# Two-layer causal transformer forward pass with rotary attention and feed-forward blocks

A Trainium2 kernel in raw Bass, and a series of changes to it. Each change is traced through the code, then its result is given.

The kernel runs two layers, each an attention part and a feed-forward part, as five engine programs in one block ordered by hand-placed semaphores. Attention first normalises and projects the rows, rotates queries and keys, and splits them into bf16 parts that `stack` transposes in PSUM and `store` copies into `QA` and `KA`. It then walks 4 groups of 4 heads in 40 steps each: `maxima` steps compute row maxima `LEAD` steps ahead of the `scores`, exponentials and `product` steps that use them, and `drive` rolls the middle groups into a `Fori` loop. PSUM banks 0 to 3 hold scores for the maxima, bank 6 accumulates the output, and banks 4, 5 and 7 turn among exponentials, transposed maxima and transposed outputs. `bank_free` gives the semaphore count of the last reader of a turning bank, and DMAs on the sync engine bring in each group's queries, keys and maxima.

## The inputs

The reference program's inputs, by name, type and shape:

~~~text
L0_attn_x: float32 [1, 2048, 128]
L0_attn_w_qkv: float32 [128, 384]
L0_attn_w_o: float32 [128, 128]
L0_attn_log_scale: float32 [16]
L0_ffn_w1: float32 [512, 128]
L0_ffn_b1: float32 [512]
L0_ffn_w2: float32 [128, 512]
L0_ffn_b2: float32 [128]
L1_attn_W_q: float32 [128, 128]
L1_attn_W_k: float32 [128, 128]
L1_attn_W_v: float32 [128, 128]
L1_attn_W_o: float32 [128, 128]
L1_ffn_w_gate: int32 [384, 128]
L1_ffn_w_up: int32 [384, 128]
L1_ffn_w_down: int32 [128, 384]
~~~

## The kernel

This version passes the check below. Parts that the changes do not touch are left out, as marked.

~~~python
from contextlib import ExitStack
import numpy as np
import concourse.bass as bass
from concourse import mybir
FP32, BF16, I32 = mybir.dt.float32, mybir.dt.bfloat16, mybir.dt.int32
ALU = mybir.AluOpType
ACT = mybir.ActivationFunctionType
AX = mybir.AxisListType
P = 128
T, D = 2048, 128
H, DH = 16, 8
NT = T // P
BLK = 512
TPB = BLK // P
NB = T // BLK
TPU = 2
NU = NT // TPU
HG = 4
NG = H // HG
ROWS = 64
MROW = 48
VW = 32
HID0, HID1 = 512, 384
C0, C1 = HID0 // P, HID1 // P
EPS = 1e-5
SCALE = float(DH) ** -0.5
NEG = -1e30
FIRST = [sum(TPB * (q + 1) for q in range(b)) for b in range(NB + 1)]
STEPS = FIRST[NB]
LEAD = 18
HEAD = STEPS - LEAD
LAG = 2
NSLOT = 16
S_BANKS, E_BANKS, O_BANK, X_BANK = 0, 4, 6, 7
AT_BANKS, WO_BANKS = (0, 1, 2, 4), (3, 3, 3, 5)
TURNING = (4, 5, 7)
def block_of(step):
    return max(b for b in range(NB) if FIRST[b] <= step)
def rope_frequencies():
    gamma = np.asarray((14.134725142, 21.022039639, 25.01085758, 30.424876126), np.float32)
    inv0 = np.float32(1.0) / (gamma / gamma[0])
    inv1 = np.float32(10000.0) ** (np.float32(-2.0) * np.arange(DH // 2, dtype=np.float32) / np.float32(DH))
    return [float(v) for v in inv0], [float(v) for v in inv1.astype(np.float32)]
def wait(eng, sem, value):
    eng.wait_ge(sem, value)
    eng.sem_inc(wait.passed, 1)
class Chain:
    def __init__(self, eng, sem):
        self.eng, self.sem, self.n = eng, sem, 0
    def __call__(self, ins):
        self.n += 1
        ins.then_inc(self.sem, 1)
        self.eng.wait_ge(self.sem, self.n)
    def mark(self, ins):
        self.n += 1
        ins.then_inc(self.sem, 1)
        return self.n
def build(nc, x_in, w_qkv, w_o0, log_scale, w1, b1, w2, b2, w_q, w_k, w_v, w_o1, w_gate, w_up, w_down, out):
    ctx = ExitStack()
    with ctx:
        def sb(name, shape, dt):
            return ctx.enter_context(nc.sbuf_tensor(name, shape, dt))
        def sem(name):
            return ctx.enter_context(nc.semaphore(name))
        X = sb("x_res", [P, NT, D], FP32)
        XN = sb("x_norm", [P, NT, D], FP32)
        ATT = XN
        VX = sb("v_all", [P, NT, H, DH + 1], FP32)
        QKA = sb("q_and_k_all", [P, 2, H // 2, T], BF16)
        QA, KA = QKA[:, 0], QKA[:, 1]
# ... lines 71 to 73 left out
        VG = sb("v_group", [P, NT, HG, VW], FP32)
        WORK = sb("work", [P, 11264], FP32)
        SIN = sb("sin", [P, 2, NT, H * DH // 2], FP32)
        COS = sb("cos", [P, 2, NT, H * DH // 2], FP32)
        WQKV = sb("w_qkv_sb", [P, 2, 3 * D], FP32)
        WO = sb("w_o_sb", [P, 2, D], FP32)
        W1T = sb("w1_t", [P, HID0], FP32)
        W2T = sb("w2_t", [P, C0, D], FP32)
        WGT = sb("w_gate_t", [P, HID1], FP32)
        WUT = sb("w_up_t", [P, HID1], FP32)
        WDT = sb("w_down_t", [P, C1, D], FP32)
        B1 = sb("b1_sb", [P, C0], FP32)
        B2 = sb("b2_sb", [P, D], FP32)
        IDF = sb("ident_f", [P, P], FP32)
        IDB = sb("ident_b", [P, P], BF16)
        CM = sb("causal_b", [P, P], BF16)
        STAT = sb("ln_stat", [P, NT, 6], FP32)
        MV = sb("ln_mv", [P, NT, 2], FP32)
        VAR = sb("ln_var", [P, NT], FP32)
        ROOT = sb("ln_root", [P, NT], FP32)
        RSTD = sb("ln_rstd", [P, NT], FP32)
        MX = sb("max_parts", [P, NB, TPB, HG], FP32)
        NM = sb("neg_max", [P, TPB * HG], FP32)
        NR = sb("neg_max_rest", [P, 2, TPB * HG], FP32)
        MP = sb("neg_max_bf", [P, TPB, HG, 3], BF16)
        MT = sb("neg_max_rows", [HG * 3, 2, BLK], BF16)
        RD = sb("o_recip", [P, TPB, HG], FP32)
        PS = ctx.enter_context(nc.psum_tensor("ps", [P, 8, 512], FP32))
        def bank(n):
            return PS[:, n, :]
        def bank_bf(n):
            return PS[:, n, :].bitcast(BF16)
        def work(at, n):
            return WORK[:, at:at + n]
        PR = WORK[:, 0:NSLOT * BLK].rearrange("p (s n) -> p s n", s=NSLOT)
        OT = work(NSLOT * BLK, BLK)
# ... lines 110 to 122 left out
        POSI = sb("positions_i", [P, NT], I32)
        POSF = sb("positions_f", [P, NT], FP32)
        TH0 = sb("angles_unscaled", [P, NT, DH // 2], FP32)
        ESC = sb("exp_log_scale", [P, H], FP32)
        AL = sb("mean_abs", [P, 2, C0], FP32)
        SG1, SG2 = SIN[:, 1].rearrange("p i m -> p (i m)")[:, 0:512], COS[:, 1].rearrange("p i m -> p (i m)")[:, 0:512]
        WI = [w.rearrange("p (c n) -> p c n", c=C1) for w in (WGT[:, :], WUT[:, :])] + [WDT[:, :, :]]
        TURNED = [[WQKV[:, 1, n * P:(n + 1) * P] for n in range(3)] + [WO[:, 1, :]],
# ... lines 131 to 147 left out
        def load_biases(act):
            act.dma_start(ESC[:, :], log_scale.rearrange("(a n) -> a n", a=1).broadcast_to([P, H])).then_inc(ld_b, 16)
            act.wait_ge(ld_b, 16)
            act.activation(ESC[:, :], ESC[:, :], ACT.Exp).then_inc(scale_ready, 1)
            act.dma_start(B1[:, :], b1.rearrange("(c p) -> p c", p=P), allow_slow_non_contiguous=True).then_inc(ld_b, 16)
            act.dma_start(B2[:, :], b2.rearrange("(a n) -> a n", a=1).broadcast_to([P, D])).then_inc(ld_b, 16)
# ... lines 154 to 182 left out
        def reduce_angles(dve, link, layer):
            th, k = (v[:, layer].rearrange("p i m -> p (i m)") for v in (SIN, COS))
            dve.wait_ge(turns_ready, layer + 1)
            c1 = 6.28125
            c2 = float(np.float32(np.round((2 * np.pi - c1) * 2 ** 21) / 2 ** 21))
            c3 = float(np.float32(2 * np.pi - c1 - c2))
            for c in (c1, c2, c3):
                link(dve.scalar_tensor_tensor(out=th, in0=k, scalar=-c, in1=th, op0=ALU.mult, op1=ALU.add))
            dve.tensor_scalar(th, th, 3.1415925, -3.1415925, ALU.min, ALU.max).then_inc(theta_ready, 1)
        def sines(act, layer):
            th, k = (v[:, layer].rearrange("p i m -> p (i m)") for v in (SIN, COS))
            act.wait_ge(theta_ready, layer + 1)
            act.activation(k, th, ACT.Sin, scale=0.5).then_inc(sin_ready, 1)
            act.activation(th, th, ACT.Sin).then_inc(sin_ready, 1)
# ... lines 197 to 229 left out
        def keep_weights(dve, n):
            dve.wait_ge(w_turned, n + 1)
            if n == 0:
                dve.tensor_copy(WQKV[:, 1, :], PS[:, 0, 0:3 * D])
                dve.tensor_copy(WO[:, 1, :], PS[:, 0, 3 * D:4 * D]).then_inc(w_kept, 1)
            else:
                dst = (W1T[:, :], W2T[:, :, :].rearrange("p c n -> p (c n)"), WGT[:, :], WUT[:, :],
                       WDT[:, :, :].rearrange("p c n -> p (c n)"))[n - 1]
                dve.tensor_copy(dst, PS[:, n % 4, 0:dst.shape[1]]).then_inc(w_kept, 1)
        def row_statistics(dve, link, blocks, var_ready, loaded=None):
            ts = slice(TPB * blocks[0], TPB * (blocks[-1] + 1))
            for b in blocks:
                if loaded:
                    dve.wait_ge(loaded[b], 16)
                for i in range(TPB * b, TPB * (b + 1)):
                    n = link.mark(dve.bn_stats(STAT[:, i, :], X[:, i, :]))
            dve.wait_ge(link.sem, n)
            for i in range(ts.start, ts.stop):
                m = link.mark(dve.bn_aggr(MV[:, i, :], STAT[:, i, :]))
            dve.wait_ge(link.sem, m)
            dve.tensor_scalar(VAR[:, ts], MV[:, ts, 1], EPS, None, ALU.add).then_inc(var_ready, 1)
        def root(act, n, blocks, var_ready, root_ready):
            ts = slice(TPB * blocks[0], TPB * (blocks[-1] + 1))
            act.wait_ge(var_ready, n)
            act.activation(ROOT[:, ts], VAR[:, ts], ACT.Sqrt).then_inc(root_ready, 1)
        def invert_roots(dve, link, n, blocks, root_ready):
            ts = slice(TPB * blocks[0], TPB * (blocks[-1] + 1))
            dve.wait_ge(root_ready, n)
            link(dve.reciprocal(RSTD[:, ts], ROOT[:, ts]))
            link(dve.tensor_tensor(ROOT[:, ts], RSTD[:, ts], RSTD[:, ts], ALU.mult))
            link(dve.tensor_tensor(ROOT[:, ts], ROOT[:, ts], VAR[:, ts], ALU.mult))
            link(dve.tensor_scalar(ROOT[:, ts], ROOT[:, ts], -0.5, 1.5, ALU.mult, ALU.add))
            link(dve.tensor_tensor(RSTD[:, ts], RSTD[:, ts], ROOT[:, ts], ALU.mult))
        def normalise_rows(dve, b):
            for i in range(TPB * b, TPB * (b + 1)):
                last = dve.tensor_scalar(XN[:, i, :], X[:, i, :], MV[:, i, 0:1], RSTD[:, i:i + 1],
                                         ALU.subtract, ALU.mult)
            return last
        def attention(layer):
            L = f"l{layer}_"
# ... lines 270 to 277 left out
            pv_done, o_kept, o_turned = sem(L + "pv_done"), sem(L + "o_kept"), sem(L + "o_turned")
            recip, o_ready, normed = sem(L + "recip"), normalised[layer], att_normed[layer]
            turned, kept = sem(L + "xn_turned"), sem(L + "xn_kept")
            qkv_ready, qk_kept, v_kept = sem(L + "qkv_ready"), sem(L + "qk_kept"), sem(L + "v_kept")
            chain, rotated, rest1, rest2 = sem(L + "op_chain"), sem(L + "rotated"), sem(L + "rest1"), sem(L + "rest2")
            high, mid, low, doubled = sem(L + "high"), sem(L + "mid"), sem(L + "low"), sem(L + "doubled")
            edge, stacked, stored = sem(L + "edge"), sem(L + "stacked"), sem(L + "stacks_stored")
            QK = work(0, NU * 512).rearrange("p (u t a n) -> p u t a n", u=NU, t=TPU, a=2)
            ROT = [work(4096 + 512 * n, 512) for n in range(2)]
            tmp = [work(5120 + 256 * n, 256).rearrange("p (a t m) -> p t a m", t=TPU, a=2) for n in range(4)]
            R1, R2 = work(6144, 512), work(6656, 512)
            ASM = [work(7168 + 2048 * n, 2048).bitcast(BF16).rearrange("p (a t h c) -> p a t h c", t=TPU, a=2, h=H)
                   for n in range(2)]
            XNV = VG[:, :, :, :].rearrange("p i j c -> p (i j c)")
            def rows_of(v):
                return v.rearrange("p (r d) -> p r d", d=DH)
            def asm_rows(u, n):
                return ASM[u % 2].rearrange("p a t h c -> p (a t h) c")[:, :, DH * n:DH * (n + 1)]
            def part(u, a, n):
                return ASM[u % 2][:, a].rearrange("p t h c -> p (t h) c")[:, :, DH * n:DH * (n + 1)]
            def words(u, a):
                return ASM[u % 2][:, a].rearrange("p t h c -> p (t h) c").bitcast(I32)\
                    .rearrange("p r (n w) -> p r n w", w=DH // 2)
            BESIDE = {2: range(0, 2), 3: range(2, 4), 4: range(4, 5), 5: range(5, 6), 6: range(6, 9), 7: range(9, 12)}
            BEHIND = range(12, LEAD)
            M_END = {FIRST[b + 1] - 1: b for b in range(NB)}
            PREPARE = 22
            TURN_WEIGHTS = {23: (0,), 28: (1, 2, 3), 29: (4, 5)}
            TURN_ATT, PROJECT_ATT = {31: 0, 33: 1, 35: 2}, {32: 0, 34: 1, 36: 2}
            M_TURN, O_TURN, O_KEEP = 1, 4, 2
            def max_step(t):
                b = block_of(t)
                c, q = divmod(t - FIRST[b], TPB)
                return b, c, q, (BLK if c < b else P * (q + 1))
            def exp_step(s):
                b = block_of(s)
                kt = s - FIRST[b]
                return b, kt, P * max(0, kt - TPB * b)
            def beside(g, s, nxt):
                return (g, s + LEAD) if s < HEAD else (nxt, s - HEAD) if nxt is not None else None
            def maxima_ended(g, s, nxt, ago):
                t = s + LEAD - ago
                who, t = (g, t) if t < STEPS else (nxt, t - STEPS)
                return (who, M_END[t]) if t in M_END and who is not None else None
            def block_ended(g, s, prev, ago):
                t = s - ago
                who, t = (g, t) if t >= 0 else (prev, t + STEPS)
                return (who, M_END[t]) if t in M_END and who is not None else None
            def drive(eng, step):
                for s in range(HEAD):
                    step(0, s, None, None)
                with eng.Fori(0, NG - 1) as g:
                    for s in range(HEAD, STEPS):
                        step(g, s, None, g + 1)
                    for s in range(HEAD):
                        step(g + 1, s, g, None)
                for s in range(HEAD, STEPS):
                    step(NG - 1, s, None, None)
            def wait_for(eng, sem, value):
                if not (isinstance(value, int) and value <= 0):
                    if eng.engine in (mybir.EngineType.Pool, mybir.EngineType.SP):
                        wait(eng, sem, value)
                    else:
                        eng.wait_ge(sem, value)
            USES = []
# ... lines 343 to 347 left out
            def turning_bank(s, kind, n):
                return TURNING[USES.index((s % STEPS, kind, n)) % len(TURNING)]
            def max_bank(g, b):
                at = FIRST[b + 1] - 1 - LEAD + M_TURN
                return X_BANK if isinstance(g, int) and g == 0 and at < 0 else turning_bank(at, "max", b)
            def out_bank(b):
                return turning_bank(FIRST[b + 1] - 1 + O_TURN, "out", b)
            def bank_free(g, s, kind, n, prev):
                at = USES.index((s, kind, n)) - len(TURNING)
                while True:
                    if at < 0 and prev is None:
                        return e_done, 0
                    s, kind, n = USES[at % len(USES)]
                    before = 0 if at >= 0 else -1
                    if kind == "exp":
                        return e_done, g * (4 * STEPS) + (before * 4 * STEPS + 4 * s + n + 1)
                    if kind == "max":
                        ahead = 1 if s >= HEAD + M_TURN else 0
                        if not (isinstance(g, int) and g + before + ahead == NG):
                            return m_kept, g * NB + ((before + ahead) * NB + n + 1)
                    if kind == "out":
                        behind = 1 if s < O_TURN else 0
                        if not (isinstance(g, int) and g + before - behind < 0):
                            return o_ready, g * NB + ((before - behind) * NB + n + 1)
                    at -= len(TURNING)
            def sync(sp):
                if layer == 0:
                    load_inputs(sp)
                def load_max(g, b):
                    cols = slice(BLK * b, BLK * (b + 1))
                    for j in range(HG):
                        rows = slice(ROWS * (j % 2), ROWS * (j % 2) + 32)
                        sp.dma_start(QK1[32 * j:32 * j + 32, :, cols],
                                     QKA[rows, :, bass.ds(g * 2 + j // 2, 1), cols].squeeze(2)).then_inc(p1_loaded[b], 16)
                def load_exp(g, b):
                    cols = slice(BLK * b, BLK * (b + 1))
                    for j in range(2):
                        rows = slice(ROWS * j, ROWS * (j + 1))
                        sp.dma_start(K2[rows, j:HG:2, cols], KA[rows, bass.ds(g * 2, 2), cols]).then_inc(p2_loaded[b], 16)
                    sp.dma_start(Q2[:, :, cols], QA[:, bass.ds(g * 2, 2), cols]).then_inc(p2_loaded[b], 16)
                def write_max(g, b):
                    wait_for(sp, m_kept, g * NB + (b + 1))
                    wait_for(sp, p2_loaded[b], g * 48 + 48)
                    for j in range(HG):
                        at = ROWS * (j % 2) + MROW
                        sp.dma_start(Q2[at:at + 3, j // 2, BLK * b:BLK * (b + 1)], MT[3 * j:3 * j + 3, b % 2, :])\
                          .then_inc(m_written[b], 16)
                for b in range(NB):
                    sp.wait_ge(stored, 8 * (b + 1))
                    load_max(0, b)
                    if b == NB - 1:
                        write_max(0, 0)
                    sp.wait_ge(zeroed, 1)
                    load_exp(0, b)
                write_max(0, 1)
                with sp.Fori(0, NG - 1) as g:
                    write_max(g, 2)
                    for b in range(NB):
                        wait_for(sp, s_full, g * (2 * STEPS) + 2 * (FIRST[NB - 1] + TPB * (b + 1)))
                        load_max(g + 1, b)
                    write_max(g, 3)
                    for b in range(NB):
                        wait_for(sp, e_full, g * (4 * STEPS) + 4 * (FIRST[NB - 1] + TPB * (b + 1)))
                        load_exp(g + 1, b)
                        if b < 2:
                            write_max(g + 1, b)
                write_max(NG - 1, 2)
                write_max(NG - 1, 3)
                for b in range(NB):
                    sp.wait_ge(p1_loaded[b], 64 * NG)
                    sp.wait_ge(p2_loaded[b], 48 * NG)
                    sp.wait_ge(m_written[b], 64 * NG)
            def tensor(pe):
                def maxima(g, t, pairs=(0, 1)):
                    b, c, q, w = max_step(t)
                    if t == FIRST[b] and 0 in pairs:
                        wait_for(pe, p1_loaded[b], g * 64 + 64)
                    at = P * (TPB * b + q)
                    for pair in pairs:
                        wait_for(pe, s_read, g * (2 * STEPS) + (2 * t + pair - 1))
                        for j in (2 * pair, 2 * pair + 1):
                            rows = slice(32 * j, 32 * j + 32)
                            last = pe.matmul(PS[:, S_BANKS + j, 0:w], QK1[rows, 0, at:at + P],
                                             QK1[rows, 1, BLK * c:BLK * c + w], start=True, stop=(c < b))
                        if c == b:
                            for j in (2 * pair, 2 * pair + 1):
                                last = pe.matmul(PS[:, S_BANKS + j, w - P:w], IDB[:, :], CM[:, :],
                                                 start=False, stop=True)
                        last.then_inc(s_full, 1)
                def turn_max(g, b, at=None):
                    wait_for(pe, mp_ready, g * NB + (b + 1))
                    if at is None:
                        wait_for(pe, m_kept, b)
                    else:
                        wait_for(pe, *bank_free(*at))
                    for q in range(TPB):
                        last = pe.transpose(bank_bf(max_bank(g, b))[0:3 * HG, q * P:(q + 1) * P],
                                            MP[:, q, :, :].rearrange("p j n -> p (j n)"), IDB[:, :])
                    last.then_inc(m_turned, 1)
                def scores(g, s, j, prev):
# ... lines 448 to 452 left out
                    pe.matmul(PS[:, turning_bank(s, "exp", j), 0:BLK - q0], K2[:, j, kt * P:(kt + 1) * P],
                              Q2[:, j // 2, BLK * b + q0:BLK * (b + 1)], start=True, stop=True).then_inc(e_full, 1)
                def product(g, s):
                    b, kt, q0 = exp_step(s)
                    if kt == 0:
                        wait_for(pe, o_kept, g * NB + b)
                        wait_for(pe, v_loaded, g * NB + (b + 1))
                    wait_for(pe, e_done, g * (4 * STEPS) + 4 * (s + 1))
                    if kt >= TPB * b:
                        wait_for(pe, masked, g * NT + (kt + 1))
# ... lines 463 to 466 left out
                    last.then_inc(pv_done, 1)
                def turn_output(g, b, at=None):
                    wait_for(pe, o_kept, g * NB + (b + 1))
                    if at is not None:
                        wait_for(pe, *bank_free(*at))
                    for q in range(TPB):
                        last = pe.transpose(PS[:, out_bank(b), q * P:(q + 1) * P], OT[:, q * P:(q + 1) * P], IDF[:, :])
                    last.then_inc(o_turned, 1)
                def lead(g, t):
                    maxima(g, t)
                    if t - M_TURN in M_END:
                        turn_max(g, M_END[t - M_TURN])
                def step(g, s, prev, nxt):
                    at = beside(g, s, nxt)
                    scores(g, s, 0, prev)
                    if at:
                        maxima(*at, (0,))
                    scores(g, s, 1, prev)
                    if s >= LAG:
                        product(g, s - LAG)
                    elif prev is not None:
                        product(prev, STEPS + s - LAG)
                    scores(g, s, 2, prev)
                    if at:
                        maxima(*at, (1,))
                    scores(g, s, 3, prev)
                    if who := maxima_ended(g, s, nxt, M_TURN):
                        turn_max(*who, (g, s, "max", who[1], prev))
                    if who := block_ended(g, s, prev, O_TURN):
                        turn_output(*who, (g, s, "out", who[1], prev))
                    if isinstance(g, int) and g == NG - 1 and s >= HEAD:
                        if s == PREPARE:
                            pe.wait_ge(s_read, NG * 2 * STEPS)
                        if layer == 0:
                            for n in TURN_WEIGHTS.get(s, ()):
                                turn_weights(pe, n)
                        if s in TURN_ATT:
                            pe.wait_ge(w_kept, len(TURNED))
                            turn_attention(pe, layer, TURN_ATT[s])
                        if s in PROJECT_ATT:
                            project_attention(pe, layer, PROJECT_ATT[s])
# ... lines 508 to 523 left out
                def stack(u):
# ... lines 525 to 527 left out
                    for f in range(4):
                        n = 4 * u + f
                        if n >= 3:
                            pe.wait_ge(stored, n - 2)
                        for k in range(4):
                            for t in range(TPU):
                                h = 8 * (f % 2) + 2 * k
                                last = pe.transpose(
                                    bank_bf(E_BANKS + n % 3)[:, (TPU * k + t) * P:(TPU * k + t + 1) * P],
                                    ASM[u % 2][:, f // 2, t, h:h + 2, :].rearrange("p h c -> p (h c)"), IDB[:, :])
                        last.then_inc(stacked, 1)
                pe.wait_ge(ident_ready, 3)
                turn(0)
# ... lines 541 to 549 left out
                    if u == 0:
                        for n in range(4, NU):
                            project(n)
                    stack(u)
                    for t in BESIDE.get(u, ()):
                        lead(0, t)
                for t in BEHIND:
                    lead(0, t)
                pe.wait_ge(stored, 4 * NU)
                pe.wait_ge(m_kept, 2)
                drive(pe, step)
                for s in range(STEPS - LAG, STEPS):
                    product(NG - 1, s)
                pe.wait_ge(o_ready, NG * NB - 1)
                pe.wait_ge(m_kept, NG * NB)
                turn_output(NG - 1, NB - 1)
            def vector(dve):
                def reduce(g, t):
# ... lines 568 to 570 left out
                    for pair in range(2):
                        wait_for(dve, s_full, g * (2 * STEPS) + (2 * t + pair + 1))
                        dve.tensor_reduce(MX[:, c, q, 2 * pair:2 * pair + 2],
                                          PS[:, S_BANKS + 2 * pair:S_BANKS + 2 * pair + 2, 0:w], AX.X, ALU.max)\
                           .then_inc(s_read, 1)
                    if t in M_END:
                        wait_for(dve, s_read, g * (2 * STEPS) + 2 * (t + 1))
                        wait_for(dve, mp_ready, g * NB + b)
                        dve.tensor_reduce(NM[:, :], MX[:, 0:b + 1, :, :].rearrange("p c q j -> p (q j) c"),
                                          AX.X, ALU.max, negate=True).then_inc(nm_ready, 1)
                def keep_max(g, b):
                    wait_for(dve, m_turned, g * NB + (b + 1))
                    before = g * 64 + (64 if b >= 2 else 0)
                    wait_for(dve, m_written[(b - 2) % NB], before)
                    dve.tensor_copy(MT[:, b % 2, :], bank_bf(max_bank(g, b))[0:3 * HG, 0:BLK]).then_inc(m_kept, 1)
                def normalise(g, b):
                    wait_for(dve, o_turned, g * NB + (b + 1))
                    o = bank(out_bank(b)).rearrange("p (q j c) -> p q j c", q=TPB, j=HG)
                    dve.reciprocal(RD[:, :, :], o[:, :, :, DH]).then_inc(recip, 1)
                    wait_for(dve, recip, g * NB + (b + 1))
                    dst = ATT[:, TPB * b:TPB * (b + 1), bass.ds(g * (HG * DH), HG * DH)]
                    dve.tensor_tensor(dst.rearrange("p q (j d) -> p q j d", d=DH), o[:, :, :, 0:DH],
                                      RD[:, :, :].unsqueeze(3).broadcast_to([P, TPB, HG, DH]), ALU.mult)\
                       .then_inc(o_ready, 1)
                def lead(g, t):
                    reduce(g, t)
                    if t - M_TURN in M_END:
                        keep_max(g, M_END[t - M_TURN])
                def step(g, s, prev, nxt):
                    if at := beside(g, s, nxt):
                        reduce(*at)
                    if at := maxima_ended(g, s, nxt, M_TURN):
                        keep_max(*at)
                    if at := block_ended(g, s, prev, O_TURN):
                        normalise(*at)
                    if isinstance(g, int) and g == NG - 1 and s >= HEAD:
                        if layer == 0 and s == PREPARE:
                            prepare_weights(dve, Chain(dve, dve_chain))
                        if layer == 0 and s == max(TURN_WEIGHTS):
                            for n in range(len(TURNED)):
                                keep_weights(dve, n)
                        if s in PROJECT_ATT:
                            keep_attention(dve, layer, PROJECT_ATT[s])
                            add_attention(dve, link, layer, PROJECT_ATT[s])
                def rotate(u):
                    dve.wait_ge(qk_kept, u + 1)
                    x1, x2 = (QK[:, u].rearrange("p t a (m two) -> p t a m two", two=2)[:, :, :, :, n] for n in (0, 1))
                    y1, y2 = (ROT[u % 2].rearrange("p (a t m two) -> p t a m two", a=2, t=TPU, two=2)[:, :, :, :, n]
                              for n in (0, 1))
                    cos, sin = (v[:, layer, TPU * u:TPU * (u + 1), :].unsqueeze(2).broadcast_to([P, TPU, 2, D // 2])
                                for v in (COS, SIN))
                    if u >= 1:
                        dve.wait_ge(rotated, u)
                    dve.tensor_tensor(tmp[0], x1, cos, ALU.mult)
                    dve.tensor_tensor(tmp[1], x2, sin, ALU.mult)
                    dve.tensor_tensor(tmp[2], x1, sin, ALU.mult)
                    link(dve.tensor_tensor(tmp[3], x2, cos, ALU.mult))
                    dve.tensor_tensor(y1, tmp[0], tmp[1], ALU.subtract)
                    dve.tensor_tensor(y2, tmp[2], tmp[3], ALU.add).then_inc(rotated, 1)
                link = Chain(dve, chain)
                if layer == 0:
                    row_statistics(dve, link, range(NB), var_ready[0], ld_x)
                    reduce_angles(dve, link, 0)
                    invert_roots(dve, link, 1, range(NB), root_ready[0])
                    for b in range(NB):
                        normalise_rows(dve, b).then_inc(normed, 1)
                else:
                    invert_roots(dve, link, 2, (NB - 1,), root_ready[2])
                    normalise_rows(dve, NB - 1).then_inc(normed, 1)
                if layer == 0:
                    cosines(dve, link, 0)
                dve.wait_ge(tables, layer + 1)
                rotate(0)
                for u in range(NU):
                    dve.wait_ge(high, u + 1)
                    dve.tensor_tensor(rows_of(R1), rows_of(ROT[u % 2]), asm_rows(u, 0), ALU.subtract).then_inc(rest1, 1)
                    if u + 1 < NU:
                        rotate(u + 1)
                    dve.wait_ge(mid, u + 1)
                    if u >= 1:
                        dve.wait_ge(low, u)
                    dve.tensor_tensor(rows_of(R2), rows_of(R1), asm_rows(u, 3), ALU.subtract).then_inc(rest2, 1)
                    for t in BESIDE.get(u - 1, ()):
                        lead(0, t)
# ... lines 655 to 658 left out
            def scalar(act):
                def keep_output(g, b):
                    wait_for(act, pv_done, g * STEPS + FIRST[b + 1])
                    wait_for(act, o_turned, g * NB + b)
                    act.activation(OT[:, :], bank(O_BANK), ACT.Copy).then_inc(o_kept, 1)
                def step(g, s, prev, nxt):
                    b, kt, q0 = exp_step(s)
                    wait_for(act, pv_done, g * STEPS + (s - NSLOT // HG + 1))
                    for j in range(HG):
                        e = 4 * s + j
                        wait_for(act, e_full, g * (4 * STEPS) + (e + 1))
                        act.activation(PR[:, e % NSLOT, 0:BLK - q0], PS[:, turning_bank(s, "exp", j), 0:BLK - q0],
                                       ACT.Exp, scale=SCALE).then_inc(e_done, 1)
                        if j == 1 and (at := block_ended(g, s, prev, O_KEEP)):
                            keep_output(*at)
                def keep_turned(b):
                    act.wait_ge(turned, b + 1)
                    act.activation(XNV[:, BLK * b:BLK * (b + 1)], bank(O_BANK + b % 2), ACT.Copy).then_inc(kept, 1)
                def keep_qkv(u):
                    act.wait_ge(qkv_ready, u + 1)
                    banks = slice(TPU * (u % 2), TPU * (u % 2) + TPU)
                    act.activation(QK[:, u].rearrange("p t a n -> p t (a n)"), PS[:, banks, 0:2 * D], ACT.Copy)\
                       .then_inc(qk_kept, 1)
                    act.activation(VX[:, TPU * u:TPU * (u + 1), :, 0:DH],
                                   PS[:, banks, 2 * D:3 * D].rearrange("p t (h d) -> p t h d", d=DH), ACT.Copy)\
                       .then_inc(v_kept, 1)
                def store(n):
                    u, f = divmod(n, 4)
                    act.wait_ge(stacked, n + 1)
                    dst = (QA, KA)[f // 2][:, 4 * (f % 2):4 * (f % 2) + 4, TPU * P * u:TPU * P * (u + 1)].bitcast(I32)
                    act.copy(dst, PS[:, E_BANKS + n % 3, :].bitcast(I32).rearrange("p (s n) -> p s n", s=4))\
                       .then_inc(stored, 1)
                if layer == 0:
                    load_biases(act)
                if layer == 0:
                    root(act, 1, range(NB), var_ready[0], root_ready[0])
                    sines(act, 0)
                keep_turned(0)
                keep_turned(1)
                if layer == 1:
                    root(act, NB, (NB - 1,), var_ready[2], root_ready[2])
                keep_qkv(0)
                keep_qkv(1)
                keep_turned(2)
                keep_qkv(2)
                keep_qkv(3)
                keep_turned(3)
                for u in range(NU):
                    act.wait_ge(rotated, u + 1)
                    if u >= 2:
                        act.wait_ge(stacked, 4 * (u - 1))
                    act.activation(asm_rows(u, 0), rows_of(ROT[u % 2]), ACT.Copy).then_inc(high, 1)
                    if u >= 1:
                        store(4 * (u - 1))
                        store(4 * (u - 1) + 1)
                    if 2 * u + 5 < NU:
                        keep_qkv(2 * u + 4)
                    act.wait_ge(rest1, u + 1)
                    act.activation(asm_rows(u, 3), rows_of(R1), ACT.Copy).then_inc(mid, 1)
                    if u >= 1:
                        store(4 * (u - 1) + 2)
                        store(4 * (u - 1) + 3)
                    if 2 * u + 5 < NU:
                        keep_qkv(2 * u + 5)
                    act.wait_ge(rest2, u + 1)
                    half = TPU * H
                    act.activation(part(u, 0, 5), rows_of(R2)[:, 0:half, :], ACT.Copy)
                    act.activation(part(u, 1, 4), rows_of(R2)[:, half:, :], ACT.Copy).then_inc(low, 1)
                for f in range(4):
                    store(4 * (NU - 1) + f)
                drive(act, step)
                keep_output(NG - 1, NB - 1)
            def gpsimd(pool):
                def load_v(g, b):
                    tiles = slice(TPB * b, TPB * (b + 1))
# ... lines 734 to 747 left out
                def lead(g, t):
                    if t in M_END:
                        split_max(g, M_END[t])
                def step(g, s, prev, nxt):
                    b, kt, q0 = exp_step(s)
                    n = s - LAG - 1 - FIRST[NB - 1]
                    if n > 0 and n % TPB == 0 and nxt is not None:
                        wait_for(pool, pv_done, g * STEPS + (s - LAG - 1))
                        load_v(nxt, n // TPB - 1)
                    if s == LAG and prev is not None:
                        wait_for(pool, pv_done, g * STEPS)
                        load_v(g, NB - 1)
                    if kt >= TPB * b:
                        wait_for(pool, e_done, g * (4 * STEPS) + 4 * (s + 1))
                        v = PR[:, 4 * s % NSLOT:4 * s % NSLOT + HG, 0:P]
                        pool.affine_select(out=v, in_=v, compare_op=ALU.is_ge, fill=0.0, base=0,
                                           pattern=[[0, HG], [1, P]], channel_multiplier=-1).then_inc(masked, 1)
                    if at := maxima_ended(g, s, nxt, 0):
                        split_max(*at)
# ... lines 767 to 785 left out
                for u in range(NU):
                    pool.wait_ge(high, u + 1)
                    for a, to in ((0, slice(1, 5, 3)), (1, slice(2, 6, 3))):
                        v = words(u, a)
# ... lines 790 to 795 left out
                    for t in BESIDE.get(u - 1, ()):
                        lead(0, t)
                pool.wait_ge(v_kept, NU)
                pool.wait_ge(qkv_ready, NU)
                pool.memset(VG[:, :, :, :], 0.0).then_inc(zeroed, 1)
                pool.wait_ge(zeroed, 3 + layer)
                for b in range(NB):
                    load_v(0, b)
                for t in (*BESIDE[NU - 1], *BEHIND):
                    lead(0, t)
                drive(pool, step)
            return sync, tensor, vector, scalar, gpsimd
        AT = work(8704, T)
        def turn_attention(pe, layer, b):
            pe.wait_ge(normalised[layer], (NG - 1) * NB + b + 1)
            for t in range(TPB):
                last = pe.transpose(PS[:, AT_BANKS[b], t * P:(t + 1) * P], ATT[:, TPB * b + t, :], IDF[:, :])
            last.then_inc(a_turned[layer], 1)
        def keep_attention(dve, layer, b):
            dve.wait_ge(a_turned[layer], b + 1)
            dve.tensor_copy(AT[:, BLK * b:BLK * (b + 1)], bank(AT_BANKS[b])).then_inc(a_kept[layer], 1)
# ... lines 817 to 831 left out
        def feed_forward(layer):
            L = f"l{layer}_"
# ... lines 834 to 839 left out
            XNT = VG[:, :, :, :].rearrange("p i j c -> p (i j c)")
            HT = [work(2048 + 512 * n, 512) for n in range(2 * nh)]
            GT = [work(6144 + 512 * n, 512) for n in range(2)]
            def tensor(pe):
                def turn(b):
                    pe.wait_ge(normed, b + 1)
# ... lines 846 to 850 left out
                def up(b):
# ... lines 852 to 855 left out
                    for c in range(nh):
                        for k, w in enumerate((W1T,) if layer == 0 else (WGT, WUT)):
                            n = ((1, 2)[layer]) * (nh * b + c) + k
                            if n >= 4:
                                pe.wait_ge(hid_done if layer == 0 or k else gate_done,
                                           n - 3 if layer == 0 else (n - 4) // 2 + 1)
                            pe.matmul(bank(n % 4), w[:, c * P:(c + 1) * P], xs, start=True, stop=True).then_inc(hid_full, 1)
                def back(b):
                    pe.wait_ge(hid_done, nh * (b + 1))
# ... lines 865 to 884 left out
            def scalar(act):
                root(act, NB - 1, range(NB - 1), var_ready[ln], root_ready[ln])
                for b in range(NB):
                    act.wait_ge(turned, b + 1)
                    act.activation(XNT[:, BLK * b:BLK * (b + 1)], bank(O_BANK + b % 2), ACT.Copy).then_inc(kept, 1)
                    if b == 0:
                        root(act, NB, (NB - 1,), var_ready[ln], root_ready[ln])
# ... lines 892 to 906 left out
                if layer == 0:
                    sines(act, 1)
                    root(act, NB - 1, range(NB - 1), var_ready[2], root_ready[2])
            def vector(dve):
                link = Chain(dve, chain)
                def add(b):
# ... lines 913 to 952 left out
                if layer == 1:
                    add(NB - 1)
            def sync(sp):
                if layer == 1:
                    for b in range(NB):
                        sp.wait_ge(x_done, b + 1)
                        sp.dma_start(out[0, BLK * b:BLK * (b + 1), :].rearrange("(i p) d -> p i d", p=P),
                                     X[:, TPB * b:TPB * (b + 1), :]).then_inc(stored, 16)
                    sp.wait_ge(stored, 16 * NB)
            return sync, tensor, vector, scalar
        att0, ff0, att1, ff1 = attention(0), feed_forward(0), attention(1), feed_forward(1)
        with nc.Block() as block:
            @block.sync
            def _(sp):
                att0[0](sp)
                att1[0](sp)
                ff1[0](sp)
            @block.tensor
            def _(pe):
                for part in (att0, ff0, att1, ff1):
                    part[1](pe)
            @block.vector
            def _(dve):
                for part in (att0, ff0, att1, ff1):
                    part[2](dve)
            @block.scalar
            def _(act):
                for part in (att0, ff0, att1, ff1):
                    part[3](act)
            @block.gpsimd
            def _(pool):
                att0[4](pool)
                att1[4](pool)
_INS = ['L0_attn_x', 'L0_attn_w_qkv', 'L0_attn_w_o', 'L0_attn_log_scale', 'L0_ffn_w1', 'L0_ffn_b1', 'L0_ffn_w2',
        'L0_ffn_b2', 'L1_attn_W_q', 'L1_attn_W_k', 'L1_attn_W_v', 'L1_attn_W_o', 'L1_ffn_w_gate', 'L1_ffn_w_up',
        'L1_ffn_w_down']
def kernel(**inputs):
    import numpy as _np
    import concourse.bacc as _bacc
# ... lines 992 to 995 left out
    for name in _INS:
        a = _np.ascontiguousarray(inputs[name])
        arrays[f"in_{name}"] = a
        args.append(nc.dram_tensor(f"in_{name}", a.shape, _mybir.dt.from_np(a.dtype), kind="ExternalInput").ap())
    args.append(nc.dram_tensor("out_x", (1, T, D), _mybir.dt.float32, kind="ExternalOutput").ap())
# ... lines 1001 to 1004 left out
~~~

## The check

Each version is built for the chip and then run in the instruction-level simulator with its race detector on. The run must end, and the outputs must be finite and agree with the reference within bounds. A version can fail by a data race (a PSUM bank conflict among them), a semaphore race, a deadlock, NaN or inf, wrong values, a read of memory that it has not written, or a refusal by the build. The simulator fills memory that was never written with NaN and refuses most reads of bytes that still belong to an earlier tile.

## Change 1, to the kernel above

~~~diff
--- before.py
+++ after.py
@@ -27,7 +27,7 @@
 NEG = -1e30
 FIRST = [sum(TPB * (q + 1) for q in range(b)) for b in range(NB + 1)]
 STEPS = FIRST[NB]
-LEAD = 18
+LEAD = 20
 HEAD = STEPS - LEAD
 LAG = 2
 NSLOT = 16
@@ -298,13 +298,14 @@
             def words(u, a):
                 return ASM[u % 2][:, a].rearrange("p t h c -> p (t h) c").bitcast(I32)\
                     .rearrange("p r (n w) -> p r n w", w=DH // 2)
-            BESIDE = {2: range(0, 2), 3: range(2, 4), 4: range(4, 5), 5: range(5, 6), 6: range(6, 9), 7: range(9, 12)}
+            BESIDE = {2: range(0, 1), 3: range(1, 3), 4: range(3, 4), 5: range(4, 6), 6: range(6, 8), 7: range(8, 12)}
             BEHIND = range(12, LEAD)
+            WARM, WARM0 = 3, 0
             M_END = {FIRST[b + 1] - 1: b for b in range(NB)}
             PREPARE = 22
             TURN_WEIGHTS = {23: (0,), 28: (1, 2, 3), 29: (4, 5)}
             TURN_ATT, PROJECT_ATT = {31: 0, 33: 1, 35: 2}, {32: 0, 34: 1, 36: 2}
-            M_TURN, O_TURN, O_KEEP = 1, 4, 2
+            M_TURN, O_TURN, O_KEEP = 2, 4, 2
             def max_step(t):
                 b = block_of(t)
                 c, q = divmod(t - FIRST[b], TPB)
@@ -472,8 +473,14 @@
                     for q in range(TPB):
                         last = pe.transpose(PS[:, out_bank(b), q * P:(q + 1) * P], OT[:, q * P:(q + 1) * P], IDF[:, :])
                     last.then_inc(o_turned, 1)
+                def stay_warm(n):
+                    for _ in range(n):
+                        pe.matmul(PS[:, O_BANK, 0:P], IDB[:, :], CM[:, :], start=True, stop=True)
                 def lead(g, t):
-                    maxima(g, t)
+                    maxima(g, t, (0,))
+                    stay_warm(WARM if t >= 12 else WARM0)
+                    maxima(g, t, (1,))
+                    stay_warm(WARM if t >= 12 else WARM0)
                     if t - M_TURN in M_END:
                         turn_max(g, M_END[t - M_TURN])
                 def step(g, s, prev, nxt):
@@ -630,10 +637,11 @@
                 link = Chain(dve, chain)
                 if layer == 0:
                     row_statistics(dve, link, range(NB), var_ready[0], ld_x)
-                    reduce_angles(dve, link, 0)
                     invert_roots(dve, link, 1, range(NB), root_ready[0])
                     for b in range(NB):
                         normalise_rows(dve, b).then_inc(normed, 1)
+                        if b == 0:
+                            reduce_angles(dve, link, 0)
                 else:
                     invert_roots(dve, link, 2, (NB - 1,), root_ready[2])
                     normalise_rows(dve, NB - 1).then_inc(normed, 1)
@@ -643,6 +651,8 @@
                 rotate(0)
                 for u in range(NU):
                     dve.wait_ge(high, u + 1)
+                    if u >= 1:
+                        dve.wait_ge(rest2, u)
                     dve.tensor_tensor(rows_of(R1), rows_of(ROT[u % 2]), asm_rows(u, 0), ALU.subtract).then_inc(rest1, 1)
                     if u + 1 < NU:
                         rotate(u + 1)
@@ -688,12 +698,17 @@
                     dst = (QA, KA)[f // 2][:, 4 * (f % 2):4 * (f % 2) + 4, TPU * P * u:TPU * P * (u + 1)].bitcast(I32)
                     act.copy(dst, PS[:, E_BANKS + n % 3, :].bitcast(I32).rearrange("p (s n) -> p s n", s=4))\
                        .then_inc(stored, 1)
+                def write_high(u):
+                    act.wait_ge(rotated, u + 1)
+                    if u >= 2:
+                        act.wait_ge(stacked, 4 * (u - 1))
+                    act.activation(asm_rows(u, 0), rows_of(ROT[u % 2]), ACT.Copy).then_inc(high, 1)
                 if layer == 0:
                     load_biases(act)
+                    root(act, 1, range(NB), var_ready[0], root_ready[0])
+                keep_turned(0)
                 if layer == 0:
-                    root(act, 1, range(NB), var_ready[0], root_ready[0])
                     sines(act, 0)
-                keep_turned(0)
                 keep_turned(1)
                 if layer == 1:
                     root(act, NB, (NB - 1,), var_ready[2], root_ready[2])
@@ -701,13 +716,10 @@
                 keep_qkv(1)
                 keep_turned(2)
                 keep_qkv(2)
+                write_high(0)
                 keep_qkv(3)
                 keep_turned(3)
                 for u in range(NU):
-                    act.wait_ge(rotated, u + 1)
-                    if u >= 2:
-                        act.wait_ge(stacked, 4 * (u - 1))
-                    act.activation(asm_rows(u, 0), rows_of(ROT[u % 2]), ACT.Copy).then_inc(high, 1)
                     if u >= 1:
                         store(4 * (u - 1))
                         store(4 * (u - 1) + 1)
@@ -720,6 +732,8 @@
                         store(4 * (u - 1) + 3)
                     if 2 * u + 5 < NU:
                         keep_qkv(2 * u + 5)
+                    if u + 1 < NU:
+                        write_high(u + 1)
                     act.wait_ge(rest2, u + 1)
                     half = TPU * H
                     act.activation(part(u, 0, 5), rows_of(R2)[:, 0:half, :], ACT.Copy)
~~~

The change sets `LEAD` to 20 and `M_TURN` to 2, redistributes `BESIDE`, adds `stay_warm` matmuls, moves `reduce_angles`, issues `write_high` earlier and adds a `rest2` wait. Two things are to be checked: whether every `store` read of bank `O_BANK` has finished before `stay_warm` writes it, and whether each rewrite of `R1` follows the previous unit's reads of it.

`store(n)` reads `PS[:, E_BANKS + n % 3, :]`, so n = 2, 5, up to 29 reads bank 6, which is `O_BANK`. In `stack(7)` the last `pe.wait_ge(stored, n - 2)` has n = 31 and asks for 29, which covers `store(0)` to `store(28)`. `lead(0, 12)` opens the `BEHIND` loop. Its `maxima` waits for `p1_loaded[2]`, whose DMA was released at `stored` 24, and for 23 counts of `s_read` from the vector engine. `stay_warm(3)` then writes `PS[:, O_BANK, 0:P]`. The wait that counts `store(29)`, `pe.wait_ge(stored, 4 * NU)`, stands behind the loop.

`R1` of unit u-1 is read by the scalar copy that raises `mid` and by the subtraction that waits for `mid` and raises `rest2`. `dve.wait_ge(rest2, u)` precedes the rewrite, so that place holds.

The scalar read of bank 6 by `store(29)` and the tensor write have no order. The Trainium skill's PSUM page calls two engines on one bank and quadrant a collision, whichever columns they touch, so this is a race.

Verdict: it fails with a data race.

Result: the version failed with a data race.

~~~text
PsumBankConflict: PSUM bank conflict (core 0): PE WRITE(ps) and the earlier Activation READ(ps) both use PSUM bank 6, partitions 0-31, and nothing orders them: the earlier instruction is Activation instruction #89 and engine PE is only synchronized with Activation instructions through #88. Two engines may not access one 2048-byte PSUM bank within the same 32-partition quadrant at the same time, reads included and whether or not their bytes overlap (here partitions 0-127 on Activation and 0-127 on PE): the bank is one single-ported RAM per partition and the hardware does not arbitrate. On trn2 the NEFF runs to completion and NRT reports TRAINIUM_NC_ERROR_TYPE_PSUM_COLLISION (NRT_EXEC_COMPLETED_WITH_ERR, code 1004), a colliding read can return corrupted data and a colliding Activation or DVE write is mostly dropped; measured for every pairing of a PE write, an Activation read or write and a DVE read or write in one block, clean across quadrants and across banks. Order the two with a semaphore wait, or put them on different banks. (neuron-cc's scheduler fences such pairs, in a pass concourse does not run; Tile serializes the accesses to each PSUM bank.)
[cut]
~~~

## Change 2, to the kernel above

~~~diff
--- before.py
+++ after.py
@@ -27,7 +27,7 @@
 NEG = -1e30
 FIRST = [sum(TPB * (q + 1) for q in range(b)) for b in range(NB + 1)]
 STEPS = FIRST[NB]
-LEAD = 18
+LEAD = 20
 HEAD = STEPS - LEAD
 LAG = 2
 NSLOT = 16
@@ -298,13 +298,13 @@
             def words(u, a):
                 return ASM[u % 2][:, a].rearrange("p t h c -> p (t h) c").bitcast(I32)\
                     .rearrange("p r (n w) -> p r n w", w=DH // 2)
-            BESIDE = {2: range(0, 2), 3: range(2, 4), 4: range(4, 5), 5: range(5, 6), 6: range(6, 9), 7: range(9, 12)}
+            BESIDE = {2: range(0, 1), 3: range(1, 3), 4: range(3, 4), 5: range(4, 6), 6: range(6, 8), 7: range(8, 12)}
             BEHIND = range(12, LEAD)
             M_END = {FIRST[b + 1] - 1: b for b in range(NB)}
             PREPARE = 22
             TURN_WEIGHTS = {23: (0,), 28: (1, 2, 3), 29: (4, 5)}
             TURN_ATT, PROJECT_ATT = {31: 0, 33: 1, 35: 2}, {32: 0, 34: 1, 36: 2}
-            M_TURN, O_TURN, O_KEEP = 1, 4, 2
+            M_TURN, O_TURN, O_KEEP = 2, 4, 2
             def max_step(t):
                 b = block_of(t)
                 c, q = divmod(t - FIRST[b], TPB)
@@ -630,10 +630,11 @@
                 link = Chain(dve, chain)
                 if layer == 0:
                     row_statistics(dve, link, range(NB), var_ready[0], ld_x)
-                    reduce_angles(dve, link, 0)
                     invert_roots(dve, link, 1, range(NB), root_ready[0])
                     for b in range(NB):
                         normalise_rows(dve, b).then_inc(normed, 1)
+                        if b == 0:
+                            reduce_angles(dve, link, 0)
                 else:
                     invert_roots(dve, link, 2, (NB - 1,), root_ready[2])
                     normalise_rows(dve, NB - 1).then_inc(normed, 1)
@@ -688,12 +689,17 @@
                     dst = (QA, KA)[f // 2][:, 4 * (f % 2):4 * (f % 2) + 4, TPU * P * u:TPU * P * (u + 1)].bitcast(I32)
                     act.copy(dst, PS[:, E_BANKS + n % 3, :].bitcast(I32).rearrange("p (s n) -> p s n", s=4))\
                        .then_inc(stored, 1)
+                def write_high(u):
+                    act.wait_ge(rotated, u + 1)
+                    if u >= 2:
+                        act.wait_ge(stacked, 4 * (u - 1))
+                    act.activation(asm_rows(u, 0), rows_of(ROT[u % 2]), ACT.Copy).then_inc(high, 1)
                 if layer == 0:
                     load_biases(act)
+                    root(act, 1, range(NB), var_ready[0], root_ready[0])
+                keep_turned(0)
                 if layer == 0:
-                    root(act, 1, range(NB), var_ready[0], root_ready[0])
                     sines(act, 0)
-                keep_turned(0)
                 keep_turned(1)
                 if layer == 1:
                     root(act, NB, (NB - 1,), var_ready[2], root_ready[2])
@@ -701,13 +707,10 @@
                 keep_qkv(1)
                 keep_turned(2)
                 keep_qkv(2)
+                write_high(0)
                 keep_qkv(3)
                 keep_turned(3)
                 for u in range(NU):
-                    act.wait_ge(rotated, u + 1)
-                    if u >= 2:
-                        act.wait_ge(stacked, 4 * (u - 1))
-                    act.activation(asm_rows(u, 0), rows_of(ROT[u % 2]), ACT.Copy).then_inc(high, 1)
                     if u >= 1:
                         store(4 * (u - 1))
                         store(4 * (u - 1) + 1)
@@ -720,6 +723,8 @@
                         store(4 * (u - 1) + 3)
                     if 2 * u + 5 < NU:
                         keep_qkv(2 * u + 5)
+                    if u + 1 < NU:
+                        write_high(u + 1)
                     act.wait_ge(rest2, u + 1)
                     half = TPU * H
                     act.activation(part(u, 0, 5), rows_of(R2)[:, 0:half, :], ACT.Copy)
~~~

The change sets `LEAD` to 20 and `M_TURN` to 2, redistributes `BESIDE`, moves `reduce_angles` behind the first `normalise_rows`, and issues `write_high(u + 1)` before the scalar engine's wait on `rest2`. Two things are to be checked: whether `turn_max` and `keep_max` still meet on the same block and bank, and whether each rewrite of `R1` is ordered after the previous unit's subtraction that reads it.

With `LEAD` 20 and `M_TURN` 2, `maxima_ended` compares s + 18 with the ends 3, 11, 23 and 39. It fires at steps 5 and 21 for blocks 2 and 3, and at 25 and 33 for blocks 0 and 1 of `nxt`. Both engines make this same call, and their `lead` functions fire at t = 5 and 13. `max_bank` computes `at` as -15, -7, 5 and 21, which modulo 40 are those steps, and both sides index it by the same block. That place holds.

For unit 0 the vector engine writes `R1`, rotates unit 1, waits for `mid` 1 and issues the subtraction that reads `R1` and raises `rest2`. `BESIDE.get(-1, ())` is empty, so next come `dve.wait_ge(high, 2)` and the write of `R1` for unit 1. `high` 2 comes from `write_high(1)`, which now stands ahead of `act.wait_ge(rest2, 1)`, so it says nothing about that subtraction.

The rewrite has no semaphore order after the read. The Trainium skill's VectorE page measures harm for a read behind a write, not for this direction; the check's detector counts it as a race.

Verdict: it fails with a data race.

Result: the version failed with a data race.

~~~text
RaceCondition: Single-core race (core 0)
WRITE(work) without proper synchronization with prior op READ(work) which is DVE instruction #74, but this WRITE is only synchronized with DVE instructions through #73.
Prior Instruction I-6749 : DVE TensorTensor wait:S[l0_mid]>=1 out=[dt.float32@work_set+6656:[[11264, 128], [1, 512]]] in=[dt.float32@work_set+6144:[[11264, 128], [1, 512]], dt.bfloat16@work_set+14360:[[22528, 128], [64, 64], [1, 8]]] op=AluOpType.subtract  update:S[l0_rest2]++1
Current Instruction I-6751 : DVE TensorTensor wait:S[l0_high]>=2 out=[dt.float32@work_set+6144:[[11264, 128], [1, 512]]] in=[dt.float32@work_set+4608:[[11264, 128], [1, 512]], dt.bfloat16@work_set+18432:[[22528, 128], [64, 64], [1, 8]]] op=AluOpType.subtract  update:S[l0_rest1]++1
~~~

## Change 3, to the kernel above

~~~diff
--- before.py
+++ after.py
@@ -27,7 +27,7 @@
 NEG = -1e30
 FIRST = [sum(TPB * (q + 1) for q in range(b)) for b in range(NB + 1)]
 STEPS = FIRST[NB]
-LEAD = 18
+LEAD = 21
 HEAD = STEPS - LEAD
 LAG = 2
 NSLOT = 16
@@ -304,7 +304,7 @@
             PREPARE = 22
             TURN_WEIGHTS = {23: (0,), 28: (1, 2, 3), 29: (4, 5)}
             TURN_ATT, PROJECT_ATT = {31: 0, 33: 1, 35: 2}, {32: 0, 34: 1, 36: 2}
-            M_TURN, O_TURN, O_KEEP = 1, 4, 2
+            M_TURN, O_TURN, O_KEEP = 2, 4, 2
             def max_step(t):
                 b = block_of(t)
                 c, q = divmod(t - FIRST[b], TPB)
@@ -603,7 +603,7 @@
                         keep_max(*at)
                     if at := block_ended(g, s, prev, O_TURN):
                         normalise(*at)
-                    if isinstance(g, int) and g == NG - 1 and s >= HEAD:
+                    if isinstance(g, int) and g == NG - 1 and s >= LEAD:
                         if layer == 0 and s == PREPARE:
                             prepare_weights(dve, Chain(dve, dve_chain))
                         if layer == 0 and s == max(TURN_WEIGHTS):
~~~

The change sets `LEAD` to 21, so `HEAD` becomes 19, sets `M_TURN` to 2, and gates the vector engine's last-group work on `s >= LEAD`. Two things are to be checked: whether that gate admits every step at which the tensor engine's `HEAD` gate expects vector work, and whether `bank_free` names the last reader of each bank that `turn_max` writes.

In the last group `drive` calls `step(NG - 1, s, None, None)` for s from 19 to 39, and the tensor engine's gate opens at 19. The vector engine's work behind its own gate is keyed to `PREPARE` = 22, `max(TURN_WEIGHTS)` = 29 and the `PROJECT_ATT` steps 32, 34 and 36. The smallest key is 22 and the gate is 21, so the excluded steps 19 and 20 carry no work and every tensor wait meets its vector partner.

`maxima_ended` compares s + 19 with 3, 11, 23 and 39, so `turn_max` runs at 4 and 20 for blocks 2 and 3 of g, and at 24 and 32 for blocks 0 and 1 of `nxt`. `bank_free` answers `e_done` for an exponential's read, `m_kept` for the copy in `keep_max`, and `o_ready` for the last read in `normalise`. Its test `s >= HEAD + M_TURN` compares with 21: it gives 0 for 4 and 20 and 1 for 24 and 32, which is the group each maximum belongs to. The counts therefore name the true readers. Block 3 is turned at step 20, ahead of its first score step, `FIRST[3]` = 24.

Verdict: it passes the check.

Result: the version passed the check.

## Change 4, to the kernel above

~~~diff
--- before.py
+++ after.py
@@ -27,8 +27,7 @@
 NEG = -1e30
 FIRST = [sum(TPB * (q + 1) for q in range(b)) for b in range(NB + 1)]
 STEPS = FIRST[NB]
-LEAD = 18
-HEAD = STEPS - LEAD
+LEAD = 20
 LAG = 2
 NSLOT = 16
 S_BANKS, E_BANKS, O_BANK, X_BANK = 0, 4, 6, 7
@@ -281,6 +280,7 @@
             qkv_ready, qk_kept, v_kept = sem(L + "qkv_ready"), sem(L + "qk_kept"), sem(L + "v_kept")
             chain, rotated, rest1, rest2 = sem(L + "op_chain"), sem(L + "rotated"), sem(L + "rest1"), sem(L + "rest2")
             high, mid, low, doubled = sem(L + "high"), sem(L + "mid"), sem(L + "low"), sem(L + "doubled")
+            rotated_too, half_chain = sem(L + "rotated_too"), sem(L + "half_chain")
             edge, stacked, stored = sem(L + "edge"), sem(L + "stacked"), sem(L + "stacks_stored")
             QK = work(0, NU * 512).rearrange("p (u t a n) -> p u t a n", u=NU, t=TPU, a=2)
             ROT = [work(4096 + 512 * n, 512) for n in range(2)]
@@ -314,7 +314,7 @@
                 kt = s - FIRST[b]
                 return b, kt, P * max(0, kt - TPB * b)
             def beside(g, s, nxt):
-                return (g, s + LEAD) if s < HEAD else (nxt, s - HEAD) if nxt is not None else None
+                return (g, s + LEAD) if s < LEAD else (nxt, s - LEAD) if nxt is not None else None
             def maxima_ended(g, s, nxt, ago):
                 t = s + LEAD - ago
                 who, t = (g, t) if t < STEPS else (nxt, t - STEPS)
@@ -324,14 +324,14 @@
                 who, t = (g, t) if t >= 0 else (prev, t + STEPS)
                 return (who, M_END[t]) if t in M_END and who is not None else None
             def drive(eng, step):
-                for s in range(HEAD):
+                for s in range(LEAD):
                     step(0, s, None, None)
                 with eng.Fori(0, NG - 1) as g:
-                    for s in range(HEAD, STEPS):
+                    for s in range(LEAD, STEPS):
                         step(g, s, None, g + 1)
-                    for s in range(HEAD):
+                    for s in range(LEAD):
                         step(g + 1, s, g, None)
-                for s in range(HEAD, STEPS):
+                for s in range(LEAD, STEPS):
                     step(NG - 1, s, None, None)
             def wait_for(eng, sem, value):
                 if not (isinstance(value, int) and value <= 0):
@@ -362,7 +362,7 @@
                     if kind == "exp":
                         return e_done, g * (4 * STEPS) + (before * 4 * STEPS + 4 * s + n + 1)
                     if kind == "max":
-                        ahead = 1 if s >= HEAD + M_TURN else 0
+                        ahead = 1 if s >= LEAD + M_TURN else 0
                         if not (isinstance(g, int) and g + before + ahead == NG):
                             return m_kept, g * NB + ((before + ahead) * NB + n + 1)
                     if kind == "out":
@@ -494,7 +494,7 @@
                         turn_max(*who, (g, s, "max", who[1], prev))
                     if who := block_ended(g, s, prev, O_TURN):
                         turn_output(*who, (g, s, "out", who[1], prev))
-                    if isinstance(g, int) and g == NG - 1 and s >= HEAD:
+                    if isinstance(g, int) and g == NG - 1 and s >= LEAD:
                         if s == PREPARE:
                             pe.wait_ge(s_read, NG * 2 * STEPS)
                         if layer == 0:
@@ -603,7 +603,7 @@
                         keep_max(*at)
                     if at := block_ended(g, s, prev, O_TURN):
                         normalise(*at)
-                    if isinstance(g, int) and g == NG - 1 and s >= HEAD:
+                    if isinstance(g, int) and g == NG - 1 and s >= LEAD:
                         if layer == 0 and s == PREPARE:
                             prepare_weights(dve, Chain(dve, dve_chain))
                         if layer == 0 and s == max(TURN_WEIGHTS):
~~~

The change sets `LEAD` to 20, removes `HEAD` in favour of `LEAD` throughout the step schedule, and allocates the semaphores `rotated_too` and `half_chain`. Two things are to be checked: whether `LEAD` equals `STEPS - LEAD` wherever it replaces `HEAD`, so that `beside` and `drive` cover every step once, and whether `bank_free` gives the right `m_kept` count at the shifted `turn_max` steps.

`FIRST[NB]` sums to 40, so `STEPS` is 40 and `STEPS - LEAD` is 20, the value of `LEAD` itself. `beside` pairs s = 0 to 19 with t = 20 to 39 of g, and s = 20 to 39 with t = 0 to 19 of `nxt`. For group 0 the `BESIDE` ranges supply t = 0 to 11 and `BEHIND` supplies 12 to 19. `drive` runs steps 0 to 19, then three trips of 20 to 39 and 0 to 19, then 20 to 39: each group gets its 40 steps once.

With `M_TURN` 1, `maxima_ended` compares s + 19 with 3, 11, 23 and 39. `turn_max` runs at 4 and 20 for blocks 2 and 3 of g, and at 24 and 32 for blocks 0 and 1 of `nxt`. `keep_max` raises `m_kept` once per block in order, so block n of group k is count 4k + n + 1. In `bank_free`, `ahead` compares s with 21, adding one group of 4 for 24 and 32 only, which yields that count. In the last group 3 + 1 equals `NG`, and the missing use is skipped. The last-group work keyed from 22 upward lies inside the gate at 20.

Verdict: it passes the check.

Result: the version passed the check.

## Change 5, on top of change 4

~~~diff
--- before.py
+++ after.py
@@ -280,7 +280,6 @@
             qkv_ready, qk_kept, v_kept = sem(L + "qkv_ready"), sem(L + "qk_kept"), sem(L + "v_kept")
             chain, rotated, rest1, rest2 = sem(L + "op_chain"), sem(L + "rotated"), sem(L + "rest1"), sem(L + "rest2")
             high, mid, low, doubled = sem(L + "high"), sem(L + "mid"), sem(L + "low"), sem(L + "doubled")
-            rotated_too, half_chain = sem(L + "rotated_too"), sem(L + "half_chain")
             edge, stacked, stored = sem(L + "edge"), sem(L + "stacked"), sem(L + "stacks_stored")
             QK = work(0, NU * 512).rearrange("p (u t a n) -> p u t a n", u=NU, t=TPU, a=2)
             ROT = [work(4096 + 512 * n, 512) for n in range(2)]
@@ -630,10 +629,11 @@
                 link = Chain(dve, chain)
                 if layer == 0:
                     row_statistics(dve, link, range(NB), var_ready[0], ld_x)
-                    reduce_angles(dve, link, 0)
                     invert_roots(dve, link, 1, range(NB), root_ready[0])
                     for b in range(NB):
                         normalise_rows(dve, b).then_inc(normed, 1)
+                        if b == 0:
+                            reduce_angles(dve, link, 0)
                 else:
                     invert_roots(dve, link, 2, (NB - 1,), root_ready[2])
                     normalise_rows(dve, NB - 1).then_inc(normed, 1)
~~~

The change removes the semaphores `rotated_too` and `half_chain`, and in layer 0 moves `reduce_angles` from before `invert_roots` to just after the first block's `normalise_rows`. Two things are to be checked: whether `sines` can receive `theta_ready` without a cycle through `root_ready`, `normed` and `keep_turned`, and whether nothing still refers to the removed semaphores.

On the scalar engine `load_biases`, `root` and `sines` come in that order, with `keep_turned(0)` behind them. `root` waits for `var_ready[0]`, which `row_statistics` raises, and then raises `root_ready[0]`. On the vector engine `invert_roots` waits for that count, `normalise_rows` of block 0 raises `normed`, and `reduce_angles` waits for `turns_ready` and raises `theta_ready`. The new dependency runs from `root` to `theta_ready`, and `root` is ahead of `sines`. `reduce_angles` does not wait for `turned` or `kept`, so `keep_turned(0)` behind `sines` closes no circle.

The moved code touches `SIN` and `COS`; the code it crosses touches `VAR`, `ROOT`, `RSTD`, `X`, `MV` and `XN`, so no data order is disturbed. `invert_roots` takes its order after `VAR` from `root_ready`, not from the calls that stood between. The `link` counter numbers its operations as they are issued, so each wait still matches its own increment.

The two removed names entered on a single allocation line in the version it starts from, with no increment or wait beside it. Removing that line takes away no order.

Verdict: it passes the check.

Result: the version passed the check.
